# A change to a kernel

A Trainium2 kernel in raw Bass. Each change is traced through the code before it is run; then its result is given, and at the end why.

## The inputs

From the reference program:

~~~python
kernel_name = 'mk_adaln_d1_jaxref_r4_5d569c'
~~~

The reference program's inputs, by name, type and shape:

~~~text
L0_attn_x: float32 [4, 2048, 256]
L0_attn_head_dim_mask: int32 [128]
L0_attn_w_q: float32 [256, 128]
L0_attn_w_k: float32 [256, 128]
L0_attn_w_v: float32 [256, 128]
L0_attn_w_o: float32 [128, 256]
L0_ffn_shared_gate: float32 [512, 256]
L0_ffn_shared_up: float32 [512, 256]
L0_ffn_shared_down: float32 [256, 512]
L0_ffn_gate_w: float32 [8, 256, 512]
L0_ffn_up_w: float32 [8, 256, 512]
L0_ffn_down_w: float32 [8, 512, 256]
L0_ffn_router_w: float32 [8, 256]
L0_ffn_routing_bias: float32 [8]
L0_c: float32 [4, 256]
L0_wmod: float32 [256, 1536]
~~~

## The kernel

This version passes the check below. Parts that the changes do not touch are left out, as marked.

~~~python
from contextlib import ExitStack
from itertools import chain
import numpy as np
import concourse.bass as bass
from concourse import mybir
F32 = mybir.dt.float32
F32R = mybir.dt.float32r
BF16 = mybir.dt.bfloat16
I32 = mybir.dt.int32
U32 = mybir.dt.uint32
ALU = mybir.AluOpType
ACT = mybir.ActivationFunctionType
AX_X = mybir.AxisListType.X
P = 128
# ... lines 15 to 17 left out
def product(pe, out, l_hi, l_lo, r_hi, r_lo, first=True, last=True):
# ... lines 19 to 21 left out
def hold(eng, d, semaphore, value):
    eng.wait_ge(semaphore, value)
    eng.sem_inc(d.passed, 1)
def attention_phase(nc, d, x, cT_in, wmod, wqkv, wo, mask, router_w, router_bias):
    NB, S, H = x.shape
    D = P
    HC = H // P
    NT = S // P
    GQ = 256
    NG = S // GQ
    ALL = NB * NG
    SCALE = float(D) ** -0.5
    PAIR = 1024
    HALF = NT // 2
    RING = 3 * HALF
    QS = NG + 1
    with ExitStack() as ctx:
        sb = lambda n, s, t: ctx.enter_context(nc.sbuf_tensor(n, s, t))
        sem = lambda n: ctx.enter_context(nc.semaphore(n))
# ... lines 41 to 43 left out
        y_bank = ctx.enter_context(nc.psum_tensor("y_bank", [P, 512], F32))
        rows, ident = d.mod_rows, d.ident
        W = d.piece
        region = lambda n, s, t, o: nc.alloc_sbuf_tensor_at(n, s, t, offset=o)
        at = lambda k: d.z_at + 4 * S * k
# ... lines 49 to 52 left out
        at = lambda k: d.w_shared_at + 4 * k
# ... lines 54 to 66 left out
        piece_raw = sb("piece_raw", [P, W], F32)
# ... lines 68 to 70 left out
        assert nc.sbuf_base >= d.h0_at + 4 * (d.steps // len(d.groups) + 3) * d.row
        wo_hi = sb("wo_hi", [P, 2, H], F32R)
        assert nc.sbuf_base >= d.h0_at + 8 * (d.steps // len(d.groups)) * d.row
        XR = sb("XR", [P, 3, 2, H], F32)
# ... lines 75 to 81 left out
        wmod_rows = region("wmod_rows", [P, 2, HC, 512], F32, d.z_at + 4 * S * 5)
        wmod_sb = flat[:, 0:HC * 6 * H].rearrange("p (k n) -> p k n", k=HC)
# ... lines 84 to 89 stand in the diff
        negmax = sb("negmax", [P, 2], F32)
        esum = sb("esum", [P, 2, 2, 2], F32)
        den = sb("den", [P, 2, 2], F32)
        rden = sb("rden", [P, 2, 2], F32)
        pT_hi = sb("pT_hi", [P, RING, GQ], F32R)
        pT_lo = sb("pT_lo", [P, RING, GQ], F32R)
        early_hi = pT_hi[:, 0:NT, :].rearrange("p (m c) q -> p m c q", c=HC)
        early_lo = pT_lo[:, 0:NT, :].rearrange("p (m c) q -> p m c q", c=HC)
        assert nc.sbuf_base <= d.xT_at
        qT_hi = sb("qT_hi", [P, QS, GQ], F32R)
# ... lines 100 to 105 stand in the diff
        x_in = [sem(f"x_in{i}") for i in range(3)]
        xr_in = [sem(f"xr_in{i}") for i in range(3)]
# ... lines 108 to 121 left out
        y_mm, x1_done = sem("y_mm"), sem("x1_done")
# ... lines 123 to 152 left out
        def store(sp, G):
# ... lines 154 to 156 left out
            if G + 3 < ALL:
                sp.wait_ge(d.stats1_done, 2 * G + 2)
# ... lines 159 to 164 left out
        def _(sp):
# ... lines 166 to 169 left out
                sp.dma_start(XS[:, m % 3], x_v[m // NG, :, t:t + 2, :]).then_inc(x_in[m % 3], 16)
            def load_piece(i):
# ... lines 172 to 179 stand in the diff
            chunk(0)
            chunk(1)
# ... lines 182 to 186 left out
            sp.dma_start(d.mod_d.rearrange("o (b k n) -> (o b) k n", b=NB, k=2), row_buf).then_inc(rows_moved, 16)
            sp.wait_ge(rows_moved, 16)
            sp.dma_start(rows[:, :, :],
                         d.mod_d.rearrange("o (b n) -> o b n", b=NB)[:, :, 0:3 * H].to_broadcast([P, NB, 3 * H])
# ... lines 191 to 197 left out
            for G in range(ALL):
# ... lines 199 to 212 left out
                if G == NG * (NB - 1) + 5:
# ... lines 214 to 216 left out
                    sp.dma_start(d.w_shared[:].bitcast(F32), d.w_parts[0].rearrange("p a n -> p (a n)")
                                 ).then_inc(d.shared_ready, 16)
# ... lines 219 to 222 left out
        def _(pool):
            d.set_constants(pool)
            def reciprocal_deviation(m):
                pool.wait_ge(stats_done, 4 * m + 4)
                pool.tensor_scalar(veps[:, m % 3, :], mv[:, m % 3, :, 1], EPS, None, ALU.add).then_inc(rstd_done, 1)
# ... lines 228 to 230 left out
            def normalise(m):
                pool.wait_ge(rstd_done, 2 * m + 2)
                for t in range(2):
                    pool.tensor_scalar(XS[:, m % 3, t, :], XS[:, m % 3, t, :], mv[:, m % 3, t, 0:1],
                                       rstd[:, m % 3, t:t + 1], ALU.subtract, ALU.mult).then_inc(xhat_done, 1)
# ... lines 236 to 240 left out
            def bounded(gate, n):
                pool.tensor_scalar(sign[:], gate, 0.0, 2.0, ALU.is_ge, ALU.mult).then_inc(row_fix, 1)
# ... lines 243 to 245 left out
                pool.tensor_tensor(gate, gate, sign[:], ALU.mult).then_inc(row_fix, 1)
                pool.wait_ge(row_fix, n + 3)
                pool.tensor_scalar(gate, gate, FLOOR, None, ALU.max).then_inc(row_fix, 1)
                pool.wait_ge(row_fix, n + 4)
                pool.tensor_tensor(gate, gate, sign[:], ALU.mult).then_inc(row_fix, 1)
                pool.wait_ge(row_fix, n + 5)
            def output_weights(b):
                if b >= 2:
                    pool.wait_ge(y_mm, NG * (b - 1))
                pool.tensor_tensor(wo_gated[:], wo_masked[:], rows[:, b, 0:H], ALU.mult).then_inc(wo_split, 1)
# ... lines 256 to 269 left out
            pool.tensor_scalar(row_buf[:, 1, 0:H], row_buf[:, 1, 0:H], 1.0, None, ALU.add).then_inc(row_fix, 1)
# ... lines 271 to 273 left out
            pool.wait_ge(rows_moved, 32)
# ... lines 275 to 283 stand in the diff
                if m > NG + 1:
# ... lines 285 to 418 left out
        def _(pe):
# ... lines 420 to 535 left out
            def project(G):
# ... lines 537 to 546 left out
                mm.then_inc(y_mm, 1)
# ... lines 548 to 589 left out
        def _(dve):
# ... lines 591 to 597 left out
            def normalise(m):
                dve.wait_ge(rstd_done, 2 * m + 2)
                for t in range(2):
                    dve.tensor_scalar(XS[:, m % 3, t, :], XS[:, m % 3, t, :], mv[:, m % 3, t, 0:1],
                                      rstd[:, m % 3, t:t + 1], ALU.subtract, ALU.mult).then_inc(xhat_done, 1)
# ... lines 603 to 611 left out
            def values_queries_low(m):
# ... lines 613 to 617 left out
                dve.scalar_tensor_tensor(out=lo, in0=vq_home(m)[:, GQ:2 * GQ], scalar=SCALE, in1=hi.bitcast(F32),
                                         op0=ALU.mult, op1=ALU.subtract).then_inc(vq_lo_done, 1)
            def queries_low(m):
                dve.wait_ge(vq_hi_done, 2 * m + 1)
                hi, lo = q_of(m)
                dve.scalar_tensor_tensor(out=lo, in0=vq_home(m)[:, GQ:2 * GQ], scalar=SCALE, in1=hi.bitcast(F32),
                                         op0=ALU.mult, op1=ALU.subtract).then_inc(vq_lo_done, 1)
# ... lines 625 to 631 left out
            dve.tensor_scalar(ce[:], ce[:], 1.0, None, ALU.add).then_inc(silu_c, 1)
# ... lines 633 to 635 left out
            dve.tensor_tensor(cT[:], cT[:], ce[:], ALU.mult).then_inc(silu_c, 1)
# ... lines 637 to 641 left out
            dve.tensor_scalar(mod_cols[:, 1], cols[:, 1], 1.0, None, ALU.add).then_inc(mod_fix, 1)
# ... lines 643 to 653 left out
            dve.tensor_scalar(wo_masked[:], wo_raw, mask_f[:], None, ALU.mult).then_inc(w_split, 1)
# ... lines 655 to 681 left out
            def denominators(G):
                dve.wait_ge(exp_done, 4 * G + 4)
                dve.tensor_reduce(den[:, G % 2, :], esum[:, G % 2, :, :], AX_X, ALU.add).then_inc(den_done, 1)
# ... lines 685 to 689 left out
            def residual(G):
                dve.wait_ge(y_mm, G + 1)
                dve.wait_ge(den_done, 2 * G + 2)
                dve.wait_ge(xr_in[G % 3], 16 * (G // 3 + 1))
                for c in range(2):
                    tile = XR[:, G % 3, c, :]
                    dve.scalar_tensor_tensor(out=tile, in0=y_bank[:, H * c:H * c + H],
                                             scalar=rden[:, G % 2, c:c + 1], in1=tile,
                                             op0=ALU.mult, op1=ALU.add).then_inc(x1_done, 1)
            def residual_statistics(G):
                for c in range(2):
                    dve.wait_ge(x1_done, 2 * G + c + 1)
                    dve.bn_stats(d.stats1[:, 2 * G + c, :], XR[:, G % 3, c, :]).then_inc(d.stats1_done, 1)
# ... lines 703 to 706 left out
            for G in range(ALL):
# ... lines 708 to 717 left out
                for b in range(NB - 1):
                    if G == NG * (b + 1) + 2:
                        dve.wait_ge(d.stats1_done, 2 * NG * (b + 1))
# ... lines 721 to 767 left out
def gated_blocks(ctx, nc, d, tag, count, H, I):
    HC, IC = H // P, I // P
    HALF_IC = IC // 2
    f = Namespace()
    sb = lambda n, s, t: ctx.enter_context(nc.sbuf_tensor(f"{tag}_{n}", s, t))
    sem = lambda n: ctx.enter_context(nc.semaphore(f"{tag}_{n}"))
    f.bank = [ctx.enter_context(nc.psum_tensor(f"{tag}_bank{i}", [P, 512], F32)) for i in range(8)]
    g_bank, u_bank, a_bank, x_bank = f.bank[0:4]
    f.y_bank = f.bank[4:6]
# ... lines 777 to 785 left out
    f.gate_mm, f.up_mm, f.silu_done, f.prod_done = sem("gate_mm"), sem("up_mm"), sem("silu_done"), sem("prod_done")
    f.aT_mm, f.aT_hi_done, f.aT_lo_done = sem("aT_mm"), sem("aT_hi_done"), sem("aT_lo_done")
    f.y_mm, f.y_out = sem("y_mm"), sem("y_out")
    of_two = x_bank[:, 0:2 * HC * P].rearrange("p (c t n) -> p c t n", c=HC, t=2)
# ... lines 790 to 795 left out
    def up_home(k):
        return (u_bank, a_bank)[k % 2]
    def pe_turn_rows(pe, m, columns, rows, ready, value, free=None, taken=0):
        pe.wait_ge(ready, value)
# ... lines 800 to 806 left out
    def pe_turn_two(pe, m, rows, ready, value):
        pe.wait_ge(ready, value)
# ... lines 809 to 814 left out
    def pe_pair_gate_up(pe, m, k, weights, up_free, value, beside=iter(())):
# ... lines 816 to 819 left out
        for out, hi, lo, done in ((g_bank, *weights[0], f.gate_mm), (up_home(k), *weights[1], f.up_mm)):
            if done is f.up_mm and inside(value - 1, count):
                pe.wait_ge(up_free, value)
# ... lines 823 to 835 left out
    def pe_pair_down(pe, t, homes, weights, parts=(0, 1)):
        hi, lo = weights[2]
        for half in parts:
            a_hi, a_lo = aT_home(homes[half])
            for i in range(HALF_IC):
                c = HALF_IC * half + i
                o = 2 * P * i + P * t
                mm = product(pe, f.y_bank[t][:, 0:H], a_hi[:, o:o + P], a_lo[:, o:o + P],
                             hi(c), lo(c), c == 0, c == IC - 1)
        if parts[-1] == 1:
            mm.then_inc(f.y_mm, 1)
    def act_both_high(act, m, k):
        both_high(act, d, x_bank, m, k)
    def act_two_high(act, m, slot):
        act.wait_ge(f.xT_mm, m + 2)
        act.activation(two_rows(xT_hi, slot), of_two, ACT.Copy).then_inc(f.xT_hi_done, 2)
    def act_pair_products_high(act, m, at):
        act.wait_ge(f.prod_done, m + 1)
        act.activation(aT_home(at)[0], prod[:], ACT.Copy).then_inc(f.aT_hi_done, 1)
# ... lines 855 to 867 left out
    def dve_products(dve, m, up):
        dve.wait_ge(f.silu_done, m + 1)
        dve.wait_ge(f.up_mm, m + 1)
        if inside(m - 1, count):
            dve.wait_ge(f.aT_lo_done, m)
        dve.tensor_tensor(prod[:], silu_g[:], up[:, 0:I], ALU.mult).then_inc(f.prod_done, 1)
    f.pair_rows, f.up_home = pair_rows, up_home
    f.pe_turn_rows, f.pe_turn_two = pe_turn_rows, pe_turn_two
    f.pe_pair_gate_up, f.pe_pair_down = pe_pair_gate_up, pe_pair_down
    f.act_both_high, f.act_two_high, f.act_silu = act_both_high, act_two_high, act_silu
    f.act_pair_products_high = act_pair_products_high
    f.dve_both_low, f.dve_two_low, f.dve_products = dve_both_low, dve_two_low, dve_products
# ... lines 880 to 884 left out
    H = d.row - 4
    b = m // d.TB
    return d.mod_rows[:, b:b + d.NB // 2 + 1:d.NB // 2, k * H:k * H + H]
def both_rows(t, k):
    first = k // 2 % 2
    return t[:, first:3:2 - first, :, k % 2, :]
def normalise_rows(act, d, m):
    for part in range(2):
        n = m + d.steps * part
        act.activation(rows_at(d, m)[:, part, :], d.Z[:, d.home(n), :], ACT.Identity, scale=d.rstd[:, n:n + 1],
                       bias=d.offset[:, n:n + 1]).then_inc(d.norm_done, 1)
def scale_rows(dve, d, m):
    dve.wait_ge(d.norm_done, 2 * m + 2)
    dve.tensor_tensor(rows_at(d, m), rows_at(d, m), both_halves(d, m, 2), ALU.mult).then_inc(d.scaled_done, 1)
def shift_rows(dve, d, m):
    dve.wait_ge(d.scaled_done, m + 1)
    dve.tensor_tensor(rows_at(d, m), rows_at(d, m), both_halves(d, m, 1), ALU.add).then_inc(d.rows_ready, 1)
def turn_rows_of(pe, d, bank, m):
    HC = (d.row - 4) // P
# ... lines 904 to 916 left out
def join_statistics(dve, d, b):
# ... lines 918 to 922 left out
    dve.tensor_tensor(both, mean(0), mean(1), ALU.add).then_inc(d.moments, 1)
    dve.tensor_tensor(squares, second(0), second(1), ALU.add).then_inc(d.moments, 1)
    dve.wait_ge(d.moments, 5 * b + 3)
    dve.scalar_tensor_tensor(out=gap, in0=gap, scalar=(d.row - 4) / 4.0, in1=gap,
                             op0=ALU.mult, op1=ALU.mult).then_inc(d.moments, 1)
    dve.wait_ge(d.moments, 5 * b + 4)
    dve.tensor_tensor(squares, squares, gap, ALU.add).then_inc(d.moments, 1)
# ... lines 930 to 936 left out
def offsets(dve, d, first, last):
    tb = slice(d.TB * first, d.TB * last + d.TB)
    dve.wait_ge(d.rstd_done, 2 * last + 2)
    dve.scalar_tensor_tensor(out=d.offset[:, tb], in0=d.mean_sum[:, tb], scalar=-0.5, in1=d.rstd[:, tb],
                             op0=ALU.mult, op1=ALU.mult).then_inc(d.offset_done, 1)
# ... lines 942 to 945 left out
def columns_of(parts, lo_at, o, n):
    return lambda c: parts[:, o + n * c:o + n * c + n], lambda c: parts[:, lo_at + o + n * c:lo_at + o + n * c + n]
def ffn_phase(nc, d, out):
    E, I, W, ROW = d.E, d.I, d.piece, d.row
    H = ROW - 4
    HC, IC = H // P, I // P
    NB, NT, TB = d.NB, d.NT, d.TB
    T = P * NT
    STEPS = d.steps
    ALL = STEPS + d.extra
    B = d.blocks
    NP = d.pairs
    L0 = ALL + 2 * NP
    LATE = NT - ALL
    GROUPS = len(d.groups)
    GS = STEPS // GROUPS
    RING = d.ring
# ... lines 963 to 984 stand in the diff
    with ExitStack() as ctx:
        sb = lambda n, s, t: ctx.enter_context(nc.sbuf_tensor(n, s, t))
        sem = lambda n: ctx.enter_context(nc.semaphore(n))
        f = gated_blocks(ctx, nc, d, "f", L0 + LATE, H, I)
# ... lines 989 to 992 left out
        spare = d.spare
        SLOT = 2 * GS * ROW
        in_slot = lambda ap: ap.rearrange("p (s t h) -> p s t h", s=2, t=GS)
# ... lines 996 to 1005 stand in the diff
        late_norm = of_two(more[:, o:o + 2 * H])
        assert o + 2 * H <= SLOT
        h = more[:, SLOT:SLOT + 4 * ROW].rearrange("p (s t h) -> p s t h", s=2, t=2)
        o = SLOT + 4 * ROW
        y, late_vt = (of_two(more[:, o + 2 * H * k:o + 2 * H * k + 2 * H]) for k in range(2))
        assert o + 4 * H <= 2 * SLOT
        rstd, offset = d.rstd, d.offset
# ... lines 1013 to 1016 left out
        slots = d.w_all[:, 0, 0:SLOTS * C * H].bitcast(F32).rearrange("p (r t h) -> p r t h", r=SLOTS, t=C)
        three = lambda n, t=F32: sb(n, [P, GS, 2, E], t)
# ... lines 1019 to 1022 left out
        slot = rest
# ... lines 1024 to 1033 left out
        PLAN_GROUP = GROUPS - 4
        behind = h_rows[PLAN_GROUP % RING].rearrange("p s t h -> p (s t h)")[:, 0:B * E].rearrange(
# ... lines 1036 to 1041 left out
        free_i = sb("free_i", [1, E], I32)
        x_loaded, gate_loaded = d.x_loaded, sem("s_gate_loaded")
# ... lines 1044 to 1050 stand in the diff
        sent = [sem(f"sent{i}") for i in range(RING)]
        free_known, padded, plan = sem("free_known"), sem("padded"), sem("plan")
# ... lines 1053 to 1055 left out
        y_in = [sem(f"y_in{i}") for i in range(SLOTS)]
        y_sum = [sem(f"y_sum{i}") for i in range(SLOTS)]
        gated_done, out_done, stored = sem("gated"), sem("out_done"), sem("stored")
# ... lines 1059 to 1061 left out
        ROUTE = SCORED + 6
        PLAN = 20 + E - 1
# ... lines 1064 to 1069 stand in the diff
        def at(j):
            return slice(j, j + 1) if isinstance(j, int) else ds(j, 1)
# ... lines 1072 to 1079 left out
        def experts(eng, j):
            at_pack = at(j // 2 if isinstance(j, int) else half(j, 0))
# ... lines 1082 to 1090 left out
        def home(m):
            return m % 3 if m < ALL else (0, 3, 1, 2)[(m - ALL) % 4]
        def step_of(s):
            return STEPS + s if s < d.extra else L0 + s - d.extra
        def single_norm(s):
            return early_norm[:, s % 2, :] if s < d.extra else late_norm[:, s % 2, :]
        def single_vt(s):
            return early_vt[:, s % 2, :] if s < d.extra else late_vt[:, s % 2, :]
        def shared_count(m):
# ... lines 1100 to 1105 stand in the diff
                         .to_broadcast([P, NB, H])).then_inc(gate_loaded, 16)
            for j in range(2):
                for k in range(HC):
                    src = d.mod_d.rearrange("o (b j c p) -> p (o j) c b", b=NB, j=4, c=HC)[:, j + 1, k, :]
                    sp.dma_start(d.mod_cols[:, j, k, :], src, allow_slow_non_contiguous=True).then_inc(gate_loaded, 16)
            for semaphore, value in d.x1_stored:
                sp.wait_ge(semaphore, value)
# ... lines 1113 to 1116 left out
            sp.dma_start(d.x_rows[d.spare_row:d.spare_row + 2 * P * E, :].rearrange("(e p) h -> p e h", p=P),
                         d.pad[:].unsqueeze(1).to_broadcast([P, 2 * E, ROW])).then_inc(padded, 16)
# ... lines 1119 to 1128 stand in the diff
                sp.dma_start(d.x_rows[ds(row, 2 * P), :].rearrange("(e p) h -> p e h", p=P),
                             d.pad[:].unsqueeze(1).to_broadcast([P, 2, ROW])).then_inc(padded, 16)
            for b in range(NB):
                sp.wait_ge(x_loaded[b], 16)
# ... lines 1133 to 1140 stand in the diff
                    end = sp.value_load(d.ends_i[0:1, e - 2:e - 1], min_val=0, max_val=2 * NP)
                    hold(sp, d, f.y_mm, end + ALL)
                for k in range(PIECES):
# ... lines 1144 to 1168 stand in the diff
        def _(pool):
            d.set_tables(pool)
            deviations(pool, d, NB - 1)
            for g, (first, size) in enumerate(d.groups):
                pool.wait_ge(rows_ready, first + size)
                pool.wait_ge(placed, 2 * g + 2)
                for i in range(size):
                    for part in range(2):
                        n = STEPS * part + first + i
                        for k in range(2):
                            pool.indirect_dma_start(
                                d.x_rows, bass.IndirectOffsetOnAxis(ap=place_i[:, k, n:n + 1], axis=0),
                                h_rows[g % RING][:, part, i, :], None).then_inc(sent[g % RING], 16)
            pool.wait_ge(padded, 16 * (E + 1))
            pool.wait_ge(plan, PLAN)
            for i in range(RING):
                pool.wait_ge(sent[i], ONCE * (GROUPS // RING))
# ... lines 1186 to 1203 left out
            load(0, 0)
            load(1, 1)
# ... lines 1206 to 1212 stand in the diff
        @block.scalar
        def _(act):
            def normalise(m):
                if m % TB == 0:
                    act.wait_ge(offset_done, m // TB + 1)
# ... lines 1218 to 1223 stand in the diff
            def normalise_single(s):
                if s >= 2:
                    act.wait_ge(f.xT_mm, step_of(s - 2) + 1)
                n = STEPS + s
                act.activation(single_norm(s), Z[:, d.home(n), :], ACT.Identity, scale=rstd[:, n:n + 1],
                               bias=offset[:, n:n + 1]).then_inc(single_done, 1)
            def single_high(s):
                m = step_of(s)
                b = (STEPS + s) // TB
                act.wait_ge(f.xT_mm, m + 1)
                if s == 0:
                    act.wait_ge(gate_loaded, 80)
# ... lines 1236 to 1242 left out
                act.activation(f.pair_rows(f.xT_hi, m), single_vt(s).rearrange("p (c t) -> p c t", t=P),
                               ACT.Copy).then_inc(f.xT_hi_done, 1)
# ... lines 1245 to 1250 stand in the diff
                    act.wait_ge(d.w_ready, 16 * PIECES * e + 64)
                act.activation(of_half(d.w_cur_hi, n), raw_half(e, n), ACT.Copy).then_inc(w_hi_done, 1)
            for n in range(ALL):
                if n + 3 < STEPS:
                    normalise(n + 3)
                elif n + 3 < ALL:
                    normalise_single(n + 3 - STEPS)
                if n >= 1:
                    f.act_pair_products_high(act, n - 1, home(n - 1))
# ... lines 1260 to 1262 left out
                elif n + 2 < ALL:
# ... lines 1264 to 1277 left out
            def output(j, par, t):
                act.wait_ge(f.y_mm, 2 * j + (ALL + t + 1))
# ... lines 1280 to 1326 left out
        def _(pe):
# ... lines 1328 to 1374 left out
            def down_two(j, par, e):
# ... lines 1376 to 1378 left out
                for t in range(2):
                    if inside(j - 1, NP):
                        pe.wait_ge(y_copied, 2 * j + (t - 1))
                    else:
                        pe.wait_ge(f.y_out, ALL - 1 + t)
                    f.pe_pair_down(pe, t, (home(k), home(k + 1)), (None, None, (columns(2 * W), columns(3 * W))))
            def bank_free(m):
                if m >= L0 and m - 2 < L0:
# ... lines 1387 to 1397 stand in the diff
                if 0 < n < ALL - 2:
                    turn(n + 2)
                elif n + 1 == ALL:
# ... lines 1401 to 1403 left out
                if n % GS == 1 and 1 <= n // GS <= GROUPS:
                    ranks(n // GS - 1)
# ... lines 1406 to 1408 left out
                f.pe_pair_gate_up(pe, n, n, shared_weights, f.prod_done, n - 1,
                                  chain(router(n), [lambda: turn(2)] if n == 0 else []) if routed else iter(()))
# ... lines 1411 to 1416 left out
            def step(j, par):
                if par == 0:
                    who[:] = experts(pe, j)
                last = isinstance(j, int) and j == NP - 1
# ... lines 1421 to 1434 left out
            for i in range(LATE):
                m = L0 + i
                if i + 2 < LATE:
# ... lines 1438 to 1440 left out
                elif i % 2:
                    down_pair(m - 3)
                f.pe_pair_gate_up(pe, m, m, shared_weights, f.prod_done, m - 1)
            last = L0 + LATE - 2
            for k in range(2):
                pe.wait_ge(f.aT_lo_done, last + k + 1)
# ... lines 1447 to 1453 stand in the diff
                scale_rows(dve, d, m)
# ... lines 1455 to 1461 left out
            def add_logits(n):
                dve.wait_ge(logit_turned, n // 2 + 1)
# ... lines 1464 to 1479 stand in the diff
                return h_rows[g % RING][:, :, :, H + j].rearrange("p s t -> p t s")
            three_d = lambda v: v[:, :, :, :].rearrange("p t s e -> p (t s) e")
            two_d = lambda v: v[:, :, :].rearrange("p t s -> p (t s)")
            wide = lambda v: two_d(v).unsqueeze(2).to_broadcast([P, 2 * GS, E])
            codes = d.codes[:].unsqueeze(1).to_broadcast([P, 2 * GS, E])
# ... lines 1485 to 1508 left out
            def scores(g):
                first, size = d.groups[g]
# ... lines 1511 to 1517 left out
            def place(g):
                first, size = d.groups[g]
# ... lines 1520 to 1524 left out
                for k, (pick, to) in enumerate(((pick1, riding(g, 1)), (pick2, place2[:]))):
                    routed(dve.tensor_tensor(three_d(coded), three_d(slot), three_d(pick), ALU.mult))
                    routed(dve.tensor_reduce(to, coded[:], AX_X, ALU.add))
                    dve.tensor_copy(in_group(place_i[:, k, :], first, size), to).then_inc(placed, 1)
# ... lines 1529 to 1541 left out
            def plan_counts():
                dve.wait_ge(sent[PLAN_GROUP % RING], ONCE * (PLAN_GROUP // RING + 1))
# ... lines 1544 to 1586 left out
            def tell(j, par):
# ... lines 1588 to 1590 left out
                rows_of = d.block_rows[:, at(j), :].rearrange("p o t -> p (o t)")
                dve.tensor_tensor(is_first[:, par, :], ride[:, par, :, 1], rows_of, ALU.is_equal).then_inc(told, 1)
                dve.wait_ge(told, 4 * j + 1)
                dve.scalar_tensor_tensor(out=goes_to[:, par, :], in0=is_first[:, par, :], scalar=-float(T),
                                         in1=ride[:, par, :, 0], op0=ALU.mult, op1=ALU.add).then_inc(told, 1)
                dve.tensor_tensor(score[:, par, :], is_first[:, par, :], ride[:, par, :, 3], ALU.mult).then_inc(told, 1)
                dve.wait_ge(told, 4 * j + 3)
                dve.tensor_tensor(score[:, par, :], score[:, par, :], ride[:, par, :, 2], ALU.add).then_inc(told, 1)
            def split_low(j, n, e):
                dve.wait_ge(w_hi_done, 2 * j + n + 1)
# ... lines 1601 to 1625 stand in the diff
            d.last_statistics()
            dve.wait_ge(d.stats1_done, NT)
            join_statistics(dve, d, NB - 1)
            for n in range(ALL):
                if n == 2:
# ... lines 1631 to 1638 stand in the diff
                    shared_out(n - 3)
                if n >= 1:
                    f.dve_pair_products_low(dve, n - 1, home(n - 1))
                if n + 2 < STEPS:
                    f.dve_both_low(dve, n + 2, n + 2)
                elif n + 2 < ALL:
                    single_low(n + 2 - STEPS)
                elif n + 1 == ALL:
# ... lines 1647 to 1649 left out
                if n == STEPS + 1:
                    dve.tensor_copy(free_i[:], base[0:1, GROUPS, :]).then_inc(free_known, 1)
# ... lines 1652 to 1669 left out
            def step(j, par):
                if par == 0:
                    who[:] = experts(dve, j)
                first = isinstance(j, int) and j == 0
# ... lines 1674 to 1680 stand in the diff
                    split_low(j, 1, who[1 + par])
                if inside(j + 1, NP):
# ... lines 1683 to 1685 left out
                f.dve_pair_products_low(dve, m, home(k))
# ... lines 1687 to 1690 left out
                tell(j, par)
                if inside(j + 1, NP):
# ... lines 1693 to 1726 stand in the diff
    d.minus_half = sb("minus_half", [P, 16], F32)
    d.before = sb("before", [P, P], BF16)
# ... lines 1729 to 1753 left out
        H = d.row - 4
# ... lines 1755 to 1768 left out
def layer(nc, x, mask, cT_in, wmod, wqkv, wo, shared_gate, shared_up, shared_down, router_w, router_bias,
          gate_w, up_w, down_w, out):
    d = Namespace()
    NB, S, H = x.shape
    E = router_w.shape[2]
    T = NB * S
    TOP = 2
    d.NB, d.NT, d.E = NB, T // P, E
# ... lines 1777 to 1782 left out
    I = shared_gate.shape[2]
    d.piece = H * I // P
    d.row = H + 4
    d.TB = S // P
# ... lines 1787 to 1791 left out
    d.groups = [(n, chunk) for n in range(0, d.steps, chunk)]
    d.x1 = nc.dram_tensor("x1", (T, H), F32, kind="Internal").ap()
# ... lines 1794 to 1802 stand in the diff
        sb = lambda n, s, t: ctx.enter_context(nc.sbuf_tensor(n, s, t))
        sem = lambda n: ctx.enter_context(nc.semaphore(n))
        d.mod_rows = sb("mod_rows", [P, NB, 3 * H], F32)
        d.stats1 = sb("stats1", [P, T // P, 6], F32)
        d.mean_gap, d.mean_sum, d.squares, d.rstd, d.offset = (
# ... lines 1808 to 1810 left out
        d.stats1_done = sem("stats1_done")
# ... lines 1812 to 1814 left out
        d.shared_ready = sem("shared_ready")
# ... lines 1816 to 1826 left out
        d.w_shared = nc.alloc_sbuf_tensor_at("w_shared", [P, 6 * d.piece], F32R, offset=d.w_shared_at)
        d.first_half = (0, NB // 2)
        batches = [b + NB // 2 * k for b in range(NB // 2) for k in range(2)]
        d.home = lambda n: d.TB * batches.index(n // d.TB) + n % d.TB
# ... lines 1831 to 1836 left out
        d.GS = d.steps // len(d.groups)
        slot = 2 * d.GS * d.row
        d.h0_at = base + 16 * d.piece
        d.xT_at = base + 87040
        h0 = nc.alloc_sbuf_tensor_at("h0_rows", [P, slot], F32, offset=d.h0_at)
        d.h_rows = [h0[:, 0:slot].rearrange("p (s t h) -> p s t h", s=2, t=d.GS)]
        d.xT_hi, d.xT_lo = (nc.alloc_sbuf_tensor_at(n, [P, 3, H // P, 2, P], F32R, offset=d.xT_at + 24 * H * k)
                            for k, n in enumerate(("xT_hi", "xT_lo")))
        d.norm_done, d.scaled_done, d.rows_ready = sem("norm_done"), sem("scaled_done"), sem("rows_ready")
        d.xT_mm, d.xT_hi_done, d.xT_lo_done = sem("xT_mm"), sem("xT_hi_done"), sem("xT_lo_done")
        attention_phase(nc, d, x, cT_in, wmod, wqkv, wo, mask, router_w, router_bias)
        W = d.piece
        sb("w_block", [P, 12 * W], F32)
        at = nc.sbuf_base - 48 * W
        assert at == base
# ... lines 1852 to 1857 stand in the diff
        d.more_at = nc.sbuf_base - 8 * slot
        d.consts.numbers = sb("numbers", [P, d.blocks], F32)
        d.consts.own_rows = sb("own_rows", [P, d.pairs, 2], F32)
        d.tokens = sb("tokens", [P, d.NT], F32)
# ... lines 1862 to 1865 left out
        d.I = I
        ffn_phase(nc, d, out.rearrange("b (p t) h -> b p t h", p=P))
def kernel(**inputs):
# ... lines 1869 to 1872 left out
    H = a["wmod"].shape[0]
    E, _, I = a["ffn_gate_w"].shape
# ... lines 1875 to 1901 left out
~~~

## The check

Each version is built for the chip and then run in the instruction-level simulator with its race detector on. The run must end, and the outputs must be finite and agree with the reference within bounds. A version can fail by a data race, a semaphore race, a deadlock, NaN or inf, wrong values, a read of memory that it has not written, or a refusal by the build. The simulator fills memory that was never written with NaN and refuses most reads of bytes that still belong to an earlier tile. The race detector takes semaphore waits and drains, with what follows from them, as order. Queue order serves between TensorE's matmuls and transposes, except in the row-tile case below; on another engine it does not order a compute instruction's write after an earlier compute instruction's read, whatever the distance. It also counts as data races, when nothing orders them, two engines on one PSUM bank and 32-partition quadrant, reads included; two matmuls from different row tiles of one tiling mode into one bank and quadrant; and two Pool instructions in which different Q7 cores both read or both write the same 16 partitions, the cores being counted from each operand's start partition. A wait on an engine's compute instruction covers its earlier compute instructions. Most reads of SBUF or PSUM bytes last written under another tensor's name are refused, padding included.

## Change 1, to the kernel above

~~~diff
--- before.py
+++ after.py
@@ -84,6 +84,7 @@
         w_raw = flat[:, HC * 6 * H:HC * (6 * H + 3 * D)].rearrange("p (k n) -> p k n", k=HC)
         wo_raw = flat[:, HC * (6 * H + 3 * D):HC * (6 * H + 3 * D) + H]
         row_buf = XR[0:NB, :, :, :].rearrange("p a t h -> p (a t h)")[:, 0:4 * H].rearrange("p (k n) -> p k n", k=2)
+        gate_row = sb("gate_row", [P, H], F32)
         oT_hi = sb("oT_hi", [P, GQ], F32R)
         oT_lo = sb("oT_lo", [P, GQ], F32R)
         bmax = sb("bmax", [P, 2, 3], F32)
@@ -100,6 +101,13 @@
         qT_lo = sb("qT_lo", [P, QS, GQ], F32R)
         assert nc.sbuf_base >= d.xT_at + 48 * H
         PIECES = len(d.matrices)
+        FIRST_GATED = 2
+        def of_gated(i):
+            return FIRST_GATED <= i < FIRST_GATED + NB
+        def loads_up_to(i):
+            return 16 * sum(2 if of_gated(k) else 1 for k in range(i + 1))
+        def splits_up_to(i):
+            return sum(3 if of_gated(k) else 2 for k in range(i + 1))
         piece_in, piece_split, piece_out = sem("piece_in"), sem("piece_split"), sem("piece_out")
         c_loaded, cols_loaded, rows_loaded = sem("c_loaded"), sem("cols_loaded"), sem("rows_loaded")
         w_loaded, wo_loaded = sem("w_loaded"), sem("wo_loaded")
@@ -172,8 +180,11 @@
                 if i:
                     sp.wait_ge(piece_out, 32 * i)
                 sp.dma_start(piece_raw[:], d.matrices[i]).then_inc(piece_in, 16)
+                if of_gated(i):
+                    gate = d.mod_d.rearrange("o (b n) -> o b n", b=NB)[:, i - FIRST_GATED, 3 * H:4 * H]
+                    sp.dma_start(gate_row[:], gate.to_broadcast([P, H])).then_inc(piece_in, 16)
             def store_piece(i):
-                sp.wait_ge(piece_split, 2 * i + 2)
+                sp.wait_ge(piece_split, splits_up_to(i))
                 o = W * (i % 3)
                 for part, src in enumerate((piece_hi[:].bitcast(F32), piece_raw[:])):
                     sp.dma_start(d.w_parts[i // 3, :, part, o:o + W], src).then_inc(piece_out, 16)
@@ -275,9 +286,14 @@
             pool.wait_ge(w_split, 4)
             output_weights(0)
             def split_piece(i):
-                pool.wait_ge(piece_in, 16 * i + 16)
+                pool.wait_ge(piece_in, loads_up_to(i))
+                if of_gated(i):
+                    by_chunk = piece_raw[:].rearrange("p (c h) -> p c h", h=H)
+                    pool.tensor_tensor(by_chunk, by_chunk, gate_row[:].unsqueeze(1).to_broadcast([P, W // H, H]),
+                                       ALU.mult).then_inc(piece_split, 1)
+                    pool.wait_ge(piece_split, splits_up_to(i) - 2)
                 pool.tensor_copy(piece_hi[:], piece_raw[:]).then_inc(piece_split, 1)
-                pool.wait_ge(piece_split, 2 * i + 1)
+                pool.wait_ge(piece_split, splits_up_to(i) - 1)
                 pool.tensor_tensor(piece_raw[:].bitcast(F32R), piece_raw[:], piece_hi[:].bitcast(F32),
                                    ALU.subtract).then_inc(piece_split, 1)
             for m in range(NG + 1, ALL):
@@ -963,22 +979,12 @@
     C = 2
     CHUNKS = NT // C
     SLOTS = 8
-    FIRST = 4
-    chunk_order, chunks_of = [], []
-    resting = iter(range((ALL + FIRST) // C))
+    chunks_of, k = [], 0
     for i in range(LATE):
-        chunks_of.append([])
-        goal = len(chunk_order) + (0 if i < 4 else 1 if i % 2 and i > 9 else 2)
-        if i >= FIRST + 4 and i % 2 == 0:
-            chunks_of[i].append((ALL + i - 4) // C)
-        while len(chunk_order) + len(chunks_of[i]) < goal:
-            chunks_of[i].append(next(resting))
-        first = len(chunk_order)
-        chunk_order += chunks_of[i]
-        chunks_of[i] = list(range(first, len(chunk_order)))
-    assert len(chunk_order) == CHUNKS - 2
-    chunk_order += [CHUNKS - 1, CHUNKS - 2]
-    assert sorted(chunk_order) == list(range(CHUNKS))
+        n = 0 if i < 4 else 1 if i % 2 and 9 < i < LATE - 3 else 2
+        chunks_of.append(range(k, k + n))
+        k += n
+    assert k == CHUNKS
     PIECE = I
     PIECES = 4 * W // PIECE
     Z, rows = d.Z, d.mod_rows
@@ -996,10 +1002,9 @@
         of_two = lambda ap: ap.rearrange("p (a n) -> p a n", a=2)
         more, more_at = d.more, d.more_at
         h_rows = d.h_rows = [d.h_rows[0]] + [in_slot(part[:, o:o + SLOT])
-                                             for part, o in ((spare, 4 * W), (more, 0), (more, SLOT))]
-        early_norm, early_vt, early_gys = (of_two(spare[:, SLOT + 2 * H * k:SLOT + 2 * H * k + 2 * H]) for k in range(3))
-        assert SLOT + 6 * H <= 4 * W
-        gys = [early_gys, of_two(more[:, 0:2 * H])]
+                                             for part, o in ((spare, SLOT + 4 * H), (more, 0), (more, SLOT))]
+        early_norm, early_vt = (of_two(spare[:, SLOT + 2 * H * k:SLOT + 2 * H * k + 2 * H]) for k in range(2))
+        assert 2 * SLOT + 4 * H + 2 * W <= 8 * W
         f.fourth = [nc.alloc_sbuf_tensor_at(n, [P, I], F32R, offset=more_at + 4 * (2 * H + I * k))
                     for k, n in enumerate(("aT_hi3", "aT_lo3"))]
         o = 2 * H + 2 * I
@@ -1044,7 +1049,6 @@
         router_split, offset_done = d.router_split, d.offset_done
         norm_done, scaled_done, rows_ready = d.norm_done, d.scaled_done, d.rows_ready
         single_done, vt_done = sem("single_done"), sem("f_vt_done")
-        gy_done = sem("gy_done")
         logit_mm, logit_copied, logit_turned = sem("logit_mm"), sem("logit_copied"), sem("logit_turned")
         logit_done, prob_done = sem("logit_done"), sem("prob_done")
         route, rank_mm, placed = sem("route"), sem("rank_mm"), sem("placed")
@@ -1064,6 +1068,7 @@
         ONCE = 16 * 2 * 2 * GS
         LOG_E = E.bit_length() - 1
         shared_weights = [columns_of(d.w_shared, 3 * W, W * k, n) for k, n in enumerate((I, I, H))]
+        other_down = columns_of(d.w_down, W, 0, H)
         y_v = d.y_rows[0:2 * T, :].rearrange("(k p t) h -> k p t h", k=2, p=P)
         half = lambda j, par: j // 2 if isinstance(j, int) else (j - par) // 2
         SPLIT_AT = STEPS + 7
@@ -1100,6 +1105,8 @@
             return m + 1 if m < ALL else ALL + m - L0 + 1
         def tile_of(m):
             return m if m < ALL else m - 2 * NP
+        def batch_of(m):
+            return tile_of(m) // TB
         @block.sync
         def _(sp):
             sp.dma_start(rows[:, :, 0:H], d.mod_d.rearrange("o (b n) -> o b n", b=NB)[:, :, 3 * H:4 * H]
@@ -1119,10 +1126,23 @@
             def load_weights(e, k, n):
                 o = n * k
                 part, at_w = (o // W) % 2, o % W
-                src = d.raw[e][part] if o < 2 * W else d.w_parts[(3 + e) // 3, :, part, W * ((3 + e) % 3):W * ((3 + e) % 3) + W]
+                i = d.first_down + e
+                src = d.raw[e][part] if o < 2 * W else d.w_parts[i // 3, :, part, W * (i % 3):W * (i % 3) + W]
                 sp.dma_start(d.w_all[:, e % 2, o:o + n].bitcast(F32), src[:, at_w:at_w + n]).then_inc(d.w_ready, 16)
+            def load_down(b):
+                i = 2 + b
+                sp.wait_ge(d.shared_ready, 16 * b)
+                if b % 2:
+                    to = d.w_down[:].rearrange("p (a n) -> p a n", a=2)
+                else:
+                    to = d.w_shared[:].rearrange("p (a n) -> p a n", a=2)[:, :, 2 * W:3 * W]
+                sp.dma_start(to.bitcast(F32), d.w_parts[i // 3, :, :, W * (i % 3):W * (i % 3) + W]
+                             ).then_inc(d.shared_ready, 16)
             for k in range(4):
                 load_weights(0, k, W)
+            load_down(1)
+            sp.wait_ge(f.y_mm, TB)
+            load_down(2)
             sp.wait_ge(free_known, 1)
             for e in range(E):
                 row = sp.value_load(free_i[0:1, e:e + 1], min_val=0, max_val=d.all_rows - 2 * P)
@@ -1133,8 +1153,9 @@
             sp.wait_ge(gate_loaded, 80)
             sp.wait_ge(plan, PLAN)
             sp.wait_ge(f.xT_mm, ALL)
-            sp.wait_ge(gy_done, ALL)
-            sp.wait_ge(sent[0], ONCE * (GROUPS // RING))
+            sp.wait_ge(f.y_out, ALL)
+            for i in range(2):
+                sp.wait_ge(sent[i], ONCE * (GROUPS // RING))
             sp.wait_ge(d.w_ready, 64)
             for e in range(1, E):
                 if e >= 2:
@@ -1144,25 +1165,27 @@
                     load_weights(e, k, PIECE)
                     sp.wait_ge(d.w_ready, 16 * (PIECES * (e - 1) + k + 1) + 64)
             def load(k):
-                n = C * chunk_order[k]
+                n = C * k
                 sp.dma_start(slots[:, k % SLOTS], y_v[0, :, n:n + C, :]).then_inc(y_in[k % SLOTS], 16)
+            sp.wait_ge(f.up_mm, L0)
+            load_down(3)
             sp.wait_ge(f.y_mm, L0)
             for t in range(2):
                 sp.wait_ge(y_sent[t], 16 * NP)
             for k in range(SLOTS):
                 load(k)
-            for k in range(CHUNKS):
-                if k == CHUNKS - 2:
-                    continue
+            for k in range(CHUNKS - 1):
+                n = C * k
                 sp.wait_ge(out_done, k + 1)
-                n = C * chunk_order[k]
+                sp.wait_ge(f.y_out, max(ALL, n + C))
                 sp.dma_start(out[n // TB, :, n % TB:n % TB + C, :], Z[:, d.home(n):d.home(n) + C, :]
                              ).then_inc(stored, 16)
                 if k + SLOTS < CHUNKS:
                     load(k + SLOTS)
-            n = C * chunk_order[CHUNKS - 2]
+            n = C * (CHUNKS - 1)
+            sp.wait_ge(out_done, CHUNKS)
             for t in range(C):
-                sp.wait_ge(gy_done, ALL + FIRST + t + 1)
+                sp.wait_ge(f.y_out, n + t + 1)
                 sp.dma_start(out[n // TB, :, n % TB + t, :], Z[:, d.home(n + t), :]).then_inc(stored, 16)
             sp.wait_ge(stored, 16 * (CHUNKS - 1 + C))
         @block.gpsimd
@@ -1206,7 +1229,7 @@
             pairs(pool, step)
             scatter(NP - 1, (NP - 1) % 2)
             for k in range(CHUNKS):
-                n = C * chunk_order[k]
+                n = C * k
                 pool.wait_ge(y_in[k % SLOTS], 16 * (k // SLOTS + 1))
                 pool.dma_start(slots[:, k % SLOTS], y_v[1, :, n:n + C, :], accum_op=ALU.add
                                ).then_inc(y_sum[k % SLOTS], 16)
@@ -1218,6 +1241,10 @@
                     for k in (m // TB, m // TB + NB // 2):
                         act.wait_ge(x_loaded[k], 16)
                 g = m // GS
+                if m == GS:
+                    for semaphore, value in d.x1_stored:
+                        act.wait_ge(semaphore, value)
+                    act.wait_ge(d.stats1_done, NT)
                 if m % GS == 0 and g >= RING:
                     act.wait_ge(sent[g % RING], ONCE * (g // RING))
                 normalise_rows(act, d, m)
@@ -1245,6 +1272,7 @@
             def split_high(j, n, e):
                 if isinstance(e, int):
                     act.wait_ge(sent[1], ONCE * (GROUPS // RING))
+                    act.wait_ge(f.y_mm, 2 * TB)
                     act.wait_ge(d.w_ready, 64)
                 else:
                     act.wait_ge(f.up_mm, 2 * j + (ALL + n - 1))
@@ -1387,11 +1415,15 @@
                     pe.wait_ge(y_copied, m - ALL - 1)
                 elif m >= 2:
                     pe.wait_ge(f.y_out, shared_count(m - 2))
+            def shared_of(m):
+                return shared_weights[0:2] + [other_down if batch_of(m) % 2 else shared_weights[2]]
             def down_pair(m):
                 pe.wait_ge(f.aT_lo_done, m + 2)
+                if tile_of(m) % TB == 0:
+                    pe.wait_ge(d.shared_ready, 16 * batch_of(m) + 16)
                 for t in range(2):
                     bank_free(m + t)
-                    f.pe_pair_down(pe, t, (home(m), home(m + 1)), shared_weights)
+                    f.pe_pair_down(pe, t, (home(m), home(m + 1)), shared_of(m))
             pe.wait_ge(router_split, 2)
             pe.wait_ge(d.shared_ready, 16)
             for n in range(ALL):
@@ -1447,7 +1479,7 @@
                 for t in range(2):
                     if k == 0:
                         bank_free(last + t)
-                    f.pe_pair_down(pe, t, (home(last), home(last + 1)), shared_weights, (k,))
+                    f.pe_pair_down(pe, t, (home(last), home(last + 1)), shared_of(last), (k,))
         @block.vector
         def _(dve):
             def scale(m):
@@ -1464,16 +1496,14 @@
                 parts = l_bank[:, 0:8 * E].rearrange("p (q k e) -> p q e k", k=2, e=E)
                 pair = logits[:, n % GS:n % GS + 2, :, :].rearrange("p t s e -> p (t s) e")
                 dve.tensor_reduce(pair, parts, AX_X, ALU.add).then_inc(logit_done, 1)
-            def gated(m):
+            chunks_added = []
+            def shared_out(m):
                 dve.wait_ge(f.y_mm, m + 1)
-                if m == 0:
-                    dve.wait_ge(gate_loaded, 80)
-                dve.tensor_tensor(gys[m >= L0][:, m % 2, :], f.y_bank[m % 2][:, 0:H], rows[:, tile_of(m) // TB, 0:H],
-                                  ALU.mult).then_inc(f.y_out, 1)
-            def shared_out(m):
-                dve.wait_ge(f.y_out, shared_count(m))
+                k = tile_of(m) // C
+                if k in chunks_added:
+                    dve.wait_ge(out_done, k + 1)
                 z = Z[:, d.home(tile_of(m)), :]
-                dve.tensor_tensor(z, gys[m >= L0][:, m % 2, :], z, ALU.add).then_inc(gy_done, 1)
+                dve.tensor_tensor(z, f.y_bank[m % 2][:, 0:H], z, ALU.add).then_inc(f.y_out, 1)
             def in_group(t, first, size):
                 return t.rearrange("p (s t) -> p t s", s=2)[:, first:first + size]
             def riding(g, j):
@@ -1601,25 +1631,18 @@
                 dve.tensor_tensor(of_half(d.w_cur_lo, n), raw_half(e, n), of_half(d.w_cur_hi, n).bitcast(F32),
                                   ALU.subtract).then_inc(w_lo_done, 1)
             def gate_chunk(k):
+                if k == 0:
+                    dve.wait_ge(gate_loaded, 80)
                 dve.wait_ge(y_sum[k % SLOTS], 16 * (k // SLOTS + 1))
-                c = chunk_order[k]
-                if ALL + FIRST <= C * c < NT - C:
-                    dve.wait_ge(f.y_out, shared_count(L0 + C * c + C - 1 - ALL))
-                gate = rows[:, C * c // TB, 0:H].unsqueeze(1).to_broadcast([P, C, H])
+                gate = rows[:, C * k // TB, 0:H].unsqueeze(1).to_broadcast([P, C, H])
                 dve.tensor_tensor(slots[:, k % SLOTS], slots[:, k % SLOTS], gate, ALU.mult).then_inc(gated_done, 1)
-            def output_chunk(k):
-                n = C * chunk_order[k]
+            def output_chunk(k, tiles_added):
+                n = C * k
                 own = Z[:, d.home(n):d.home(n) + C, :]
-                dve.wait_ge(gy_done, min(ALL + FIRST, max(ALL, n + C)))
+                dve.wait_ge(f.y_out, min(tiles_added, n + C))
                 dve.wait_ge(gated_done, k + 1)
                 dve.tensor_tensor(own, own, slots[:, k % SLOTS], ALU.add).then_inc(out_done, 1)
-            def add_late(i):
-                k = chunk_order.index((ALL + i) // C)
-                m = L0 + i
-                dve.wait_ge(f.y_mm, m + 1)
-                dve.wait_ge(y_sum[k % SLOTS], 16 * (k // SLOTS + 1))
-                part = slots[:, k % SLOTS, (ALL + i) % C, :]
-                dve.tensor_tensor(part, f.y_bank[m % 2][:, 0:H], part, ALU.add).then_inc(f.y_out, 1)
+                chunks_added.append(k)
             dve.tensor_copy(base[:, 0, :], d.first_row[:, 0:E]).then_inc(d.base_set, 1)
             scale(2)
             shift(2)
@@ -1631,8 +1654,6 @@
                     offsets(dve, d, NB - 1, NB - 1)
                 if n + 3 < STEPS:
                     scale(n + 3)
-                if n >= 3:
-                    gated(n - 3)
                 if n + 3 < STEPS:
                     shift(n + 3)
                 if n >= 3:
@@ -1674,7 +1695,6 @@
                 (m, k), (m1, k1) = (place_of(j, par, n) for n in range(2))
                 f.dve_pair_products_low(dve, m - 1, home(ALL - 1) if first else home(k + 3))
                 if first:
-                    gated(ALL - 3)
                     shared_out(ALL - 3)
                 f.dve_products(dve, m, f.up_home(k))
                 if inside(j - 1, NP):
@@ -1693,34 +1713,25 @@
                     rides(j + 1, 1 - par)
                 if first:
                     for t in range(2):
-                        gated(ALL - 2 + t)
                         shared_out(ALL - 2 + t)
                 f.dve_products(dve, m1, f.up_home(k1))
             pairs(dve, step)
             for i in range(LATE):
                 m = L0 + i
-                if 3 <= i < 3 + FIRST:
-                    gated(m - 3)
+                if i >= 3:
                     shared_out(m - 3)
-                elif i >= 3:
-                    add_late(i - 3)
                 f.dve_pair_products_low(dve, m - 1, home(m - 1))
                 if i + 2 < LATE:
                     single_low(d.extra + i + 2)
-                f.dve_products(dve, m, f.up_home(m))
+                if i < LATE - 1:
+                    f.dve_products(dve, m, f.up_home(m))
                 for k in chunks_of[i]:
                     gate_chunk(k)
-                    output_chunk(k)
+                    output_chunk(k, ALL + max(0, i - 2))
             last = L0 + LATE - 1
-            gate_chunk(CHUNKS - 2)
-            output_chunk(CHUNKS - 2)
+            f.dve_products(dve, last, f.up_home(last))
             f.dve_pair_products_low(dve, last, home(last))
-            add_late(LATE - 3)
-            gate_chunk(CHUNKS - 1)
-            output_chunk(CHUNKS - 1)
-            for m in (last - 1, last):
-                gated(m)
-                dve.wait_ge(out_done, CHUNKS - 1)
+            for m in range(last - 2, last + 1):
                 shared_out(m)
 def constants(nc, d, sb, sem, E, NBLK):
     d.ident = sb("ident", [P, P], F32)
@@ -1794,9 +1805,10 @@
     d.x_rows = nc.dram_tensor("x_rows", (d.all_rows, d.row), F32, kind="Internal").ap()
     d.mod_d = nc.dram_tensor("mod_d", (1, NB * 4 * H), F32, kind="Internal").ap()
     d.y_rows = nc.dram_tensor("y_rows", (TOP * T + P, H), F32, kind="Internal").ap()
-    d.w_parts = nc.dram_tensor("w_parts", ((E + 5) // 3, P, 2, 3 * d.piece), F32, kind="Internal").ap()
+    d.first_down = 2 + NB
+    d.w_parts = nc.dram_tensor("w_parts", ((d.first_down + E + 2) // 3, P, 2, 3 * d.piece), F32, kind="Internal").ap()
     one_row = lambda a: a.rearrange("p a b -> p (a b)")
-    d.matrices = [one_row(a) for a in (shared_gate, shared_up, shared_down)]
+    d.matrices = [one_row(a) for a in (shared_gate, shared_up) + NB * (shared_down,)]
     d.matrices += [one_row(down_w[e]) for e in range(E)]
     d.raw = [[one_row(a[e]) for a in (gate_w, up_w)] for e in range(E)]
     with ExitStack() as ctx:
@@ -1852,6 +1864,7 @@
         d.w_all = nc.alloc_sbuf_tensor_at("w_all", [P, 2, 4 * W], F32R, offset=at)
         d.w_cur_hi, d.w_cur_lo = (nc.alloc_sbuf_tensor_at(n, [P, 2 * H // P, I], F32R, offset=at + 8 * W * k)
                                   for k, n in ((4, "w_cur_hi"), (5, "w_cur_lo")))
+        d.w_down = nc.alloc_sbuf_tensor_at("w_down", [P, 2 * W], F32R, offset=at + 16 * W + 4 * (2 * slot + 4 * H))
         d.spare = nc.alloc_sbuf_tensor_at("spare_rows", [P, 8 * W], F32, offset=at + 16 * W)
         d.mod_cols = sb("mod_cols1", [P, 2, H // P, NB], F32)
         d.more = sb("more_rows", [P, 2 * slot], F32)
~~~

### Trace

1. Hunks in order:
- Attention allocates `gate_row` [P,H] and adds the counting helpers `loads_up_to` and `splits_up_to`.
- `load_piece` adds a gate DMA on `piece_in`. `store_piece` and `split_piece` get new values, and a Pool multiply is added.
- Chunks now run in natural order, and `chunk_order` goes.
- `h_rows[1]` moves to spare float SLOT+4H; `gys` and `gy_done` go.
- `other_down`, `batch_of`, `load_down` and `w_down` are new, using `shared_ready`.
- SP waits change before expert weights, and the store loop changes.
- ACT waits for `x1_stored` and `stats1_done` at m == GS, and for `y_mm` in `split_high`.
- PE selects `shared_of(m)`.
- DVE `shared_out` reads PSUM directly, and the late loop is reordered.
- `d.matrices` grows by NB-1 pieces.

2. Sizes. `y_bank[:, H*c:H*c+H]` and `load_down(1..3)` fit H=256, NB=4. The assert `o + 4*H <= 2*SLOT` and the old `SLOT + 6*H <= 4*W` fit GS=4, ROW=260, SLOT=2080, I=512, W=1024. G == NG*(NB-1)+5 needs NG above 5; with NG=8, TB=16, NT=64, CHUNKS=32. The new `assert k == CHUNKS`: LATE=22 gives 2*18 minus four odd i (11, 13, 15, 17) = 32, so ALL=42. These values are inferred from the asserts, and agree with one another.

3. Do the piece counts match? Piece 0: loads 16, splits 2. Piece 2: loads 64, splits 7; the multiply makes 5, waited as 7-2; the copy makes 6, waited as 7-1; the subtract makes 7, which the store waits for. Piece 5: loads 160, splits 16. Piece 6: load 176, wait 17, store 18. Two DMAs share `piece_in`, but the wait is for the full sum, and the next load follows `piece_out` 32*i. That also orders the `gate_row` rewrite after Pool's read. Closed.

4. Is `mod_d` written before the gate load? Loading piece 2 needs piece 1 stored, hence split by Pool. `split_piece` stands after Pool's `rows_moved` 32 wait, so the `mod_d` write has landed. The multiply views piece_raw as [P,4,256] against a broadcast gate; all SBUF fp32 on Pool, legal. The down matrix is consumed as `hi(c)` with n=H columns, so h is innermost and the gate lands on output columns.

5. Space: `gate_row` adds 1024 bytes below `d.xT_at`. Lower bound: XR starts at or above base+25712, then 6144+1024+2048+49152 gives 84080 against 87040, plus small tiles. Omitted allocations prevent a complete sum; the printed lines leave room. The growth only helps the qT assert.

6. Spare layout in floats: h0 0..2080, early_norm/early_vt 2080..3104, h_rows[1] 3104..5184, w_down 5184..7232. The byte offset 4*(2*slot+4H) is 4*5184, so they abut. The other names there are w_all[:,1] 0..4096, w_cur_hi 4096..6144, w_cur_lo 6144..8192.

7. Can expert splits overwrite w_down while batch 1 needs it? ACT waits `y_mm` 2*TB=32, meaning tiles 0..31 are finished, and `sent[1]` for h_rows[1]. DVE's low split waits `w_hi_done`. SPLIT_AT is STEPS+7=39, before which PE can reach y_mm 32. Expert 1's load into w_all[:,1] waits `sent[0]` and `sent[1]`, plan, `xT_mm` ALL and `y_out` ALL. That covers the h_rows[1] part 3104..4096 and the early buffers.

8. Do moved buffers meet attention's leftovers? XR starts at most 28672 bytes past base for pT to fit, so ends by spare float 4608, below w_down. h_rows[1] can overlap XR; ACT at m==4 waits for the stores and `stats1_done` NT. Could that cycle? DVE before `d.last_statistics()` needs rows 0..2, which ACT normalises before m=4 (n=1). No cycle. w_down overlaps old pT, but SP waits `x1_stored` first, and those stores depend on the final projection, hence on PE's pT reads.

9. `load_down`. Initially shared_ready is 16. b=1: piece 3 to w_down, giving 32; PE waits 32 at tile 16. b=2: after y_mm 16, so tiles 0..15 are finished with w_shared's down third; tile 32 waits 48. b=3: after `up_mm` L0, every expert gate/up product has read w_cur; tile 48 (late i=6) waits 64. Late tiles 42..47 use w_shared. The view [:, :, 2W:3W] matches `columns_of(w_shared, 3W, 2W, H)`, and w_down uses lo offset W. Each load waits the prior total, so increments do not mix. Late pairs `down_pair(m-3)`, i odd, start at even tiles, so the %TB test sees 48. The early pairing line is omitted; ALL even fits even starts.

10. w_parts: first_down=6. Expert e uses piece 6+e, matching the matrices order, and the count is the ceiling of pieces/3. Whether the omitted piece schedule covers all added pieces is not shown.

11. PSUM release: `shared_out(m)` waits y_mm m+1 and increments `y_out`, the count used by `bank_free` (shared_count(m-2)) and `down_two` (ALL-1+t). It has one PSUM input and one SBUF input, legal. For m=L0, y_mm is L0+1 and y_out ALL+1=43.

12. Z chunks, by hand. i=4: chunks 0,1; `tiles_added`=44, wait min(44,2)=2. i=13: chunk 17, tiles 34,35. i=16: chunks 21,22 hold late tiles 42..45, already added. i=21: chunk 30 waits min(61,62)=61, and late 18 gave exactly 61; chunk 31 waits 61. Then tiles 61..63 meet `k in chunks_added` and wait out_done 31 or 32. Both same-engine orders close.

13. SP now waits `y_out` max(42, 2k+2) before load(k+8). Chunk 31 needs chunk 23 stored: y_out 48, while DVE is past 61. Chunk 27 at i=19 needs 40, floor 42. No cycle. Stores: 31+2=33, and the final wait 16*(31+2) matches. Last tiles wait out_done 32 and y_out 63, 64.

14. Tail: PE's bank_free for the last tile needs late 19's `shared_out`. That follows `dve_products(last)` and the low split, whose inputs are gate/up and ACT's copy of prod, not the down product. PE issued gate/up first. The final down parts then proceed.

15. gate_chunk(0) waits gate_loaded 80 before reading rows; expert sums alone are gated there, while shared weights carry the gate. The algebra agrees.

16. Weighing: no certain fault was found. The riskiest new access is w_down reusing w_cur's bytes twice, closed by `act.wait_ge(f.y_mm, 2 * TB)` and `sp.wait_ge(f.up_mm, L0)`. Remaining doubt is the omitted allocations and schedule. A pass is expected.

Verdict before the run: it passes the check (chance of passing: 82 in 100).

### Result

The version passed the check. It also gave the right result on a Trainium2 chip.

## Why change 1 passed

A near version failed with a data race:

~~~text
RaceCondition: Single-core race (core 0)
WRITE(spare_rows_9004) without proper synchronization with prior op READ(XR) that updates x1_out1 to 176, but this WRITE only waited on x1_out1 >= 160. The prior op is SDMA packets on HWDGE queue of SP (qSPDynamicHW) engines 0,1,2,3,4,5,6,7,8,9,10,11,12,13,14,15 (#148 on engine 0).
Prior Instruction I-379 :  SP DMACopy wait:S[x1_done]>=64 out=[dt.float32@x1_set+1576448:[[4096, 128], [1, 512]]] in=[dt.float32@XR_set+512:[[1536, 128], [1, 512]]] queue=qSPDynamicHW mode=Copy oob_is_err=True cce_op=AluOpType.bypass single_packet=False ant_dge_precooked=True  update:S[x1_out1]+=16
[cut]
~~~

From that version to this one:

~~~diff
--- before.py
+++ after.py
@@ -1132,4 +1132,5 @@
             def load_down(b):
                 i = 2 + b
+                sp.wait_ge(d.shared_ready, 16 * b)
                 if b % 2:
                     to = d.w_down[:].rearrange("p (a n) -> p a n", a=2)
@@ -1241,4 +1242,8 @@
                         act.wait_ge(x_loaded[k], 16)
                 g = m // GS
+                if m == GS:
+                    for semaphore, value in d.x1_stored:
+                        act.wait_ge(semaphore, value)
+                    act.wait_ge(d.stats1_done, NT)
                 if m % GS == 0 and g >= RING:
                     act.wait_ge(sent[g % RING], ONCE * (g // RING))
~~~

The change moves `h_rows[1]` to spare floats `SLOT + 4 * H` = 3104 to 5184; the old start was `4 * W` = 4096. By the printed assert and sizes, attention's `XR` begins no lower than float 2332 and is 1536 floats long. It therefore reaches past 3104, and its last use must finish before the first write there.

The near version lacked the `if m == GS:` waits. Its message names a WRITE of `spare_rows_9004` that waited only on `x1_out1` >= 160, against the SP copy I-379, which reads `XR` and raises it to 176. I-379 waits `x1_done` >= 64 and reads at offset 512, slot 1. With 32 groups this is G = 31: slot 1 serves G = 1, 4, ..., 31, eleven stores, 11 * 16 = 176. The message does not name the writer. It is likely ACT's `normalise_rows` at m = 4, the first write of `h_rows[1]`.

The loop over `d.x1_stored` holds ACT until the stores have landed, and `stats1_done` >= NT covers the `bn_stats` reads. The rule comes from the message and the DMA skill page: only the full completion count shows that a DMA has finished.

The other differing line, `sp.wait_ge(d.shared_ready, 16 * b)`, is not tied to this message. Its absence alone was not run.

The trace in hindsight. Step 8 decided it: it placed `h_rows[1]` on `XR` and named ACT's wait at m = 4, which is what the near run shows to be needed. Its bound, float 4608 for the end of `XR`, recounts correctly, as do step 5's 84080, step 9's shared_ready totals and step 12's wait of 61. Step 16 gave the riskiest place as `w_down`; the run points to `h_rows[1]` instead. Step 2's sizes were inferred; the message's strides 1536 and 4096 agree with H = 256 and 16 tiles a batch. Steps 5, 9 and 10 rested partly on left-out allocations, pairing and piece schedule; the build and the correct outputs settle those doubts.

To carry over. When a buffer is moved onto bytes that an earlier phase still stores by DMA, find the first new writer and check that its engine waits for the full count of every last store and for the last compute read.
